# A change to a kernel

A Trainium2 kernel in raw Bass. Each change is traced through the code before it is run; then its result is given, and at the end why.

## The inputs

From the reference program:

~~~python
kernel_name = 'mk_conv_preact_d2_conv_nchw256_r4_9e6244'
_drawn_inputs = setup_inputs
def setup_inputs(seed: int=0):
    np.random.seed(seed)
    _w = jnp.asarray
    def _rec_inputs():
        import jax
        import jax.numpy as jnp
        _gk = jax.random.key(seed)
        x = -0.000125 + 0.9999 * jax.random.normal(jax.random.fold_in(_gk, 1), (2, 64, 64, 64), jnp.float32)
        return x
    x = _rec_inputs()
    def _L0_conv_setup():
        import jax, jax.numpy as jnp
        import numpy as np
        B, N, D = (2, 64, 64)
        key = jax.random.key(seed)
        ks = jax.random.split(key, 9)
        s = 1.0 / np.sqrt(D)
        return {'pair_repr': jax.random.normal(ks[0], (B, N, N, D), dtype=jnp.float32), 'Wa': jax.random.uniform(ks[1], (D, D), jnp.float32, -s, s), 'ba': jax.random.uniform(ks[2], (D,), jnp.float32, -s, s), 'Wb': jax.random.uniform(ks[3], (D, D), jnp.float32, -s, s), 'bb': jax.random.uniform(ks[4], (D,), jnp.float32, -s, s), 'Wg': jax.random.uniform(ks[5], (D, D), jnp.float32, -s, s), 'bg': jax.random.uniform(ks[6], (D,), jnp.float32, -s, s), 'Wo': jax.random.uniform(ks[7], (D, D), jnp.float32, -s, s), 'bo': jax.random.uniform(ks[8], (D,), jnp.float32, -s, s)}
    _L0_conv_all = _L0_conv_setup()
    _L0_conv_in = {k: v for k, v in _L0_conv_all.items() if k in ('Wa', 'ba', 'Wb', 'bb', 'Wg', 'bg', 'Wo', 'bo')}
    del _L0_conv_all
    def _L1_conv_setup():
        import jax, jax.numpy as jnp
        import numpy as np
        from jax import lax
        B, C, H, W = (8, 64, 32, 32)
        KS = 4
        key = jax.random.key(seed)
        x = jax.random.normal(key, (B, C, H, W), dtype=jnp.float32)
        k1 = jnp.array([1.0, 3.0, 3.0, 1.0], dtype=jnp.float32)
        k2 = jnp.outer(k1, k1)
        k2 = k2 / k2.sum() * 4.0
        filt = jnp.broadcast_to(k2[None, None, :, :], (C, 1, KS, KS)).astype(jnp.float32)
        return {'x': x, 'filt': filt}
    _L1_conv_all = _L1_conv_setup()
    _L1_conv_in = {k: v for k, v in _L1_conv_all.items() if k in ('filt',)}
    del _L1_conv_all
    return {'x': x, 'L0_conv_Wa': _L0_conv_in['Wa'], 'L0_conv_ba': _L0_conv_in['ba'], 'L0_conv_Wb': _L0_conv_in['Wb'], 'L0_conv_bb': _L0_conv_in['bb'], 'L0_conv_Wg': _L0_conv_in['Wg'], 'L0_conv_bg': _L0_conv_in['bg'], 'L0_conv_Wo': _L0_conv_in['Wo'], 'L0_conv_bo': _L0_conv_in['bo'], 'L1_conv_filt': _L1_conv_in['filt']}
def setup_inputs(seed=0):
    import zlib
    import numpy as np
    out = dict(_drawn_inputs(seed))
    spreads = {}
    factors = {}
    for name, (base, spread) in spreads.items():
        noise = np.random.default_rng([zlib.crc32(name.encode()), seed]).standard_normal(out[name].shape)
        drawn = base * np.exp(spread * noise) if base else spread * noise
        out[name] = jnp.asarray(drawn.astype(out[name].dtype))
    for name, factor in factors.items():
        out[name] = (out[name] * factor).astype(out[name].dtype)
    return out
~~~

## The kernel

This version passes the check below. Lines that stand in the diff are not repeated here, as marked.

~~~python
import numpy as np
# ... lines 2 to 47 stand in the diff
            return ctx.enter_context(nc.sbuf_tensor(name, shape, fp32))
        def pb(name, shape):
            return ctx.enter_context(nc.psum_tensor(name, shape, fp32))
# ... lines 51 to 109 stand in the diff
        a_done, abd_ready = sem("a_done"), sem("abd_ready")
        b_done, bsb_ready = sem("b_done"), sem("bsb_ready")
# ... lines 112 to 125 stand in the diff
            load_slab(0)
            sp.dma_start(par[:, 0:MASKS], params[:, 0:MASKS]).then_inc(masks_in, 16)
            load_nat(0)
            load_nat(1)
            sp.dma_start(par[:, MASKS:], params[:, MASKS:]).then_inc(params_in, 16)
            for w in range(1, WAVES):
# ... lines 132 to 180 stand in the diff
            normalise(1, range(GP, 2 * GP))
            inverse_root(1, 0, XJOBS[1])
            pool.wait_ge(params_in, 16)
            for g in range(GROUPS):
# ... lines 185 to 197 stand in the diff
        def _(act):
            act.wait_ge(half_set, 1)
            nc.scalar.activation(warm[:], half[:, 0:1], ACT.Sigmoid)
            act.wait_ge(scal_ready, 1)
# ... lines 202 to 208 stand in the diff
                nc.scalar.activation(rt[:, g, :], ps_t[:], ACT.Copy).then_inc(rt_ready, 1)
            def a_out(g):
                act.wait_ge(a_done, g + 1)
                if g >= 2:
                    act.wait_ge(ab_done, g - 1)
                src = ps_a[:].rearrange("p (c t j) -> p c t j", c=CH, t=2)
                for p2 in range(2):
                    for i2 in range(2):
                        last = nc.scalar.activation(
                            abd[64 * i2:64 * i2 + 64, g % 2, :, p2, i2, :],
                            src[64 * p2:64 * p2 + 64, :, i2, :], ACT.Identity,
                            bias=bcol[64 * p2:64 * p2 + 64, 0:1])
# ... lines 221 to 247 stand in the diff
            def link(ins):
                steps[0] += 1
                ins.then_inc(dve_step, 1)
                dve.wait_ge(dve_step, steps[0])
            products = [0]
# ... lines 253 to 402 stand in the diff
                    pe.wait_ge(norm_act, 1)
                pe.wait_ge(norm_pool, g + 1)
                if g >= 1:
                    pe.wait_ge(rt_ready, g)
                for c in range(CH):
                    p = g * GP + 2 * c
                    last = nc.tensor.transpose(ps_t[:, c * 128:(c + 1) * 128],
                                               xn[:, p:p + 2, :].rearrange("p n d -> p (n d)"), ident)
                last.then_inc(t_done, 1)
            def product_a(g):
                pe.wait_ge(rt_ready, g + 1)
                if g >= 1:
                    pe.wait_ge(abd_ready, g)
                nc.tensor.matmul(ps_a[:], W_A, rt[:, g, :], start=True, stop=True).then_inc(a_done, 1)
            def product_b(g):
                if g >= 1:
                    pe.wait_ge(bsb_ready, g)
                for c in range(CH):
                    last = nc.tensor.matmul(ps_b[:, c * 128:(c + 1) * 128], rt[:, g, c * 128:(c + 1) * 128], W_B,
                                            start=True, stop=True)
                last.then_inc(b_done, 1)
            def product_g(g):
                if g >= 1:
                    pe.wait_ge(gate_ready, g)
                nc.tensor.matmul(ps_g[:], W_G, rt[:, g, :], start=True, stop=True).then_inc(g_done, 1)
            def product_ab(g):
                pe.wait_ge(abd_ready, g + 1)
                pe.wait_ge(bsb_ready, g + 1)
                if g >= 1:
                    pe.wait_ge(zt_ready, g)
                for c in range(CH):
# ... lines 434 to 498 stand in the diff
            for n, a in arrays.items()]
    out = nc.dram_tensor("out", arrays["x"].shape, mybir.dt.float32, kind="ExternalOutput").ap()
    preact_pair_mix_blur(nc, *args, out)
    return _run(nc, [arrays], core_ids=[0]).results[0]["out"]
~~~

## The check

Each version is built for the chip and then run in the instruction-level simulator with its race detector on. The run must end, and the outputs must be finite and agree with the reference within bounds. A version can fail by a data race, a semaphore race, a deadlock, NaN or inf, wrong values, a read of memory that it has not written, or a refusal by the build. The simulator fills memory that was never written with NaN and refuses most reads of bytes that still belong to an earlier tile.

## Change 1, to the kernel above

~~~diff
--- before.py
+++ after.py
@@ -2,46 +2,45 @@
 import concourse.bass as bass
 from concourse import mybir
 from contextlib import ExitStack
-def shape_constants():
+BLOCKS = 8
+ROWS = 8
+CHUNKS = 8
+TAPS = 16
+def mask_columns():
     p = np.arange(128)
-    pair = (p % 32) // 2
-    ident = np.eye(128, dtype=np.float32)
-    average = (pair[:, None] == pair[None, :]).astype(np.float32) / 8
-    eighths = np.full((128, 128), 0.125, np.float32)
-    select = (pair[:, None] == np.arange(16)[None, :]).astype(np.float32)
-    return [average, eighths, select, ident]
-def parameter_rows(Wa, ba, Wb, bb, Wg, bg, Wo, bo, filt):
+    chunk = p // 16
+    average = (chunk[:, None] == chunk[None, :]) / 16.0
+    spread = np.full((128, 128), 1 / 16.0)
+    select = chunk[:, None] == np.arange(CHUNKS)[None, :]
+    last = p % BLOCKS == BLOCKS - 1
+    above = (p[:, None] == p[None, :] + 1) & ~last[None, :]
+    return [m.astype(np.float32) for m in (average, spread, select, np.eye(128), above, last[:, None])]
+def parameter_columns(Wa, ba, Wb, bb, Wg, bg, Wo, bo, filt):
     weights = np.zeros((128, 4, 128), np.float32)
     for n, m in enumerate((Wa, Wg, Wb, Wo)):
         weights[:64, n, :64] = m
         weights[64:, n, 64:] = m
     cols = np.tile(np.stack([ba, bg], axis=1), (2, 1))
     rows = np.tile(np.concatenate([bb, bo])[None, :], (128, 1))
-    taps = np.asarray(filt).reshape(2, 32, 16).transpose(1, 0, 2).reshape(32, 32)
-    return [weights.reshape(128, 512), cols, rows, np.tile(taps, (4, 1))]
+    taps = filt.reshape(2, CHUNKS, 2, 2, TAPS).transpose(1, 3, 0, 2, 4).reshape(16, 4 * TAPS)
+    return [weights.reshape(128, 512), cols, rows, np.repeat(taps, BLOCKS, axis=0)]
 def preact_pair_mix_blur(nc, x, params, out):
     fp32 = mybir.dt.float32
     ALU = mybir.AluOpType
     ACT = mybir.ActivationFunctionType
     B, C, H, D = x.shape
+    WP = 2 * CHUNKS
     PAIRS = B * C // 2
-    WAVES = 4
-    WP = PAIRS // WAVES
-    GP = 8
-    CH = GP // 2
+    WAVES = PAIRS // WP
+    CH = CHUNKS // 2
+    GP = 2 * CH
     GROUPS = PAIRS // GP
-    Q = 128 // (2 * WP)
-    ROWS = H // Q
-    SLABS = 2 * WP
     EPS = 1e-5
     x_nat = x.rearrange("b (g t) j d -> (t j) (b g) d", t=2)
-    mid = nc.dram_tensor("x1_scratch", (B, C, H, D), fp32, kind="Internal").ap()
-    mid_nat = mid.rearrange("b (g t) j d -> (t j) (b g) d", t=2)
-    def wave_of(t, w):
+    def slab_view(t, w, p2):
         b, h = divmod(w, WAVES // B)
-        return t[b, h * SLABS:(h + 1) * SLABS, :, :]
-    def slab_view(t, w):
-        return wave_of(t, w).rearrange("s (q r) d -> q s (r d)", q=Q)
+        return t[b, h * 2 * WP:(h + 1) * 2 * WP, :, :].rearrange(
+            "(c p t) (q r) d -> p c (t q) (r d)", p=2, t=2, q=BLOCKS)[p2]
     ctx = ExitStack()
     with ctx:
         def sb(name, shape):
@@ -51,59 +50,56 @@
         def sem(name):
             return ctx.enter_context(nc.semaphore(name))
         par = sb("par", [128, params.shape[1]])
-        ends = np.cumsum([0, 128, 128, WP, 128, 4 * 128, 2, 2 * D, 2 * 16]).tolist()
-        average, eighths, select, ident, wbd, bcol, brow, ftap = (
+        ends = np.cumsum([0, 128, 128, CHUNKS, 128, 128, 1, 4 * 128, 2, 2 * D, 4 * TAPS]).tolist()
+        average, spread, select, ident, above, last_block, wbd, bcol, brow, ftap = (
             par[:, a:b] for a, b in zip(ends, ends[1:]))
-        MASKS = ends[4]
+        MASKS = ends[6]
         W_A, W_G, W_B, W_O = (wbd[:, 128 * n:128 * n + 128] for n in range(4))
-        brow = brow.rearrange("p (n d) -> p n d", n=2)
-        ftap = ftap.rearrange("p (h k) -> p h k", h=2)
-        fsum = sb("fsum", [128, 2, 2])
-        xslab = sb("xslab", [128, WAVES, ROWS * D])
+        bb = brow[:, 0:D].rearrange("p (n d) -> p n d", n=1)
+        bo = brow[:, D:2 * D].rearrange("p (n d) -> p n d", n=1)
+        ftap = ftap.rearrange("p (n a b) -> p n a b", a=4, b=4)
+        own_taps = sb("own_taps", [128, 2, 2, 6])
+        xs = sb("xs", [128, WAVES, 2, ROWS, D])
         xnat = sb("xnat", [128, PAIRS, D])
         xn = sb("xn", [128, PAIRS, D])
-        xb = sb("xb", [128, PAIRS, D])
+        xb = sb("xb", [128, WAVES, 2, ROWS, D])
         rt = sb("rt", [128, GROUPS, CH * 128])
         abd = sb("abd", [128, 2, CH, 2, 2, 64])
-        bsb = sb("bsb", [128, GROUPS, CH, 128])
-        gate = sb("gate", [128, GROUPS, CH * 128])
-        zt = sb("zt", [128, GROUPS, CH * 128])
-        x1 = sb("x1", [128, PAIRS, D])
-        x1s = sb("x1s", [128, 2, ROWS + 1, D])
-        y = sb("y", [128, 2, ROWS, D])
-        stats = sb("stats", [128, 2, WAVES, 2, 6])
-        mv = sb("mv", [128, 2, WAVES, 2])
-        mean = sb("mean", [128, 2, WAVES])
-        dev = sb("dev", [128, 2, WAVES])
-        spread = sb("spread", [128, 2, WAVES])
-        veps = sb("veps", [128, 2, WAVES])
-        rstd = sb("rstd", [128, 2, WAVES])
-        nmr = sb("nmr", [128, 2, WAVES])
+        bsb = sb("bsb", [128, 2, CH, 128])
+        gate = sb("gate", [128, 2, CH * 128])
+        zt = sb("zt", [128, WAVES, ROWS, 128])
+        x1 = sb("x1", [128, WAVES, 2, ROWS + 1, D])
+        y = sb("y", [128, WAVES, 2, ROWS, D])
+        part = sb("part", [128, 2, WAVES, 2, 6])
+        mv = sb("mv", [128, 2, WAVES, 2, 2])
+        mean = sb("mean", [128, 2, WAVES, 2])
+        dev = sb("dev", [128, 2, WAVES, 2])
+        second = sb("second", [128, 2, WAVES, 2])
+        veps = sb("veps", [128, 2, WAVES, 2])
+        norm = sb("norm", [128, 2, WAVES, 2, 2])
+        sel = sb("sel", [128, WAVES * 4, CHUNKS])
+        scal = sb("scal", [128, WAVES, 2, 2, CHUNKS])
+        coef = sb("coef", [128, WAVES, 2, 6])
+        pad = sb("pad", [128, WAVES, 2])
+        half = sb("half", [128, 2 * WAVES])
         warm = sb("warm", [128, 1])
-        sel = sb("sel", [128, WAVES, 2, WP])
-        scal = sb("scal", [128, WAVES, 2, WP])
-        coef = sb("coef", [128, 2, 6])
-        half = sb("half", [128, WAVES])
         ps_t = pb("ps_t", [128, 512])
         ps_a = pb("ps_a", [128, 512])
         ps_b = pb("ps_b", [128, 512])
         ps_g = pb("ps_g", [128, 512])
         ps_ab = pb("ps_ab", [128, 512])
-        ps_o = pb("ps_o", [128, 512])
+        ps_o = pb("ps_o", [128, 1024])
         ps_s = pb("ps_s", [128, 512])
+        ps_stat = ps_s[:, 0:128]
+        ps_row = ps_o[:, 0:128]
         masks_in, params_in = sem("masks_in"), sem("params_in")
-        slab_in = [sem(f"slab_in{w}") for w in range(WAVES)]
+        xs_in = [sem(f"xs_in{w}") for w in range(WAVES)]
         nat_in = [sem(f"nat_in{g}") for g in range(GROUPS)]
-        mid_out = [sem(f"mid_out{w}") for w in range(WAVES)]
-        mid_in = [sem(f"mid_in{w}") for w in range(WAVES)]
-        stored = [sem(f"stored{w}") for w in range(WAVES)]
-        half_set = sem("half_set")
-        abd_zeroed = sem("abd_zeroed")
+        stored = sem("stored")
+        half_set, abd_zeroed = sem("half_set"), sem("abd_zeroed")
         dve_step = sem("dve_step")
-        to_stat = sem("to_stat")
-        stat_done = sem("stat_done")
-        veps_done, rstd_done = sem("veps_done"), sem("rstd_done")
-        scal_ready = sem("scal_ready")
+        to_stat, stat_done = sem("to_stat"), sem("stat_done")
+        veps_done, rstd_done, scal_ready = sem("veps_done"), sem("rstd_done"), sem("scal_ready")
         norm_pool, norm_dve, norm_act = sem("norm_pool"), sem("norm_dve"), sem("norm_act")
         xb_ready = sem("xb_ready")
         t_done, rt_ready = sem("t_done"), sem("rt_ready")
@@ -112,14 +108,20 @@
         g_done, gate_ready = sem("g_done"), sem("gate_ready")
         ab_done, zt_ready = sem("ab_done"), sem("zt_ready")
         o_done, x1_ready = sem("o_done"), sem("x1_ready")
+        row_done, row_ready = sem("row_done"), sem("row_ready")
         coef_ready, base_ready, y_ready = sem("coef_ready"), sem("base_ready"), sem("y_ready")
         block = ctx.enter_context(nc.Block())
         XJOBS = [range(0, 1), range(1, 2), range(2, WAVES)]
         POOL0, DVE0, ACT0 = range(0, 3), range(3, 6), range(6, 8)
+        def scalar_of(p, k):
+            w, n = divmod(p, WP)
+            return scal[:, w, k, n % 2, n // 2:n // 2 + 1]
         @block.sync
         def _(sp):
             def load_slab(w):
-                sp.dma_start(xslab[:, w, :], slab_view(x, w)).then_inc(slab_in[w], 16)
+                for p2 in range(2):
+                    sp.dma_start(xs[:, w, p2, :, :].rearrange("p r d -> p (r d)"),
+                                 slab_view(x, w, p2)).then_inc(xs_in[w], 16)
             def load_nat(g):
                 sp.dma_start(xnat[:, g * GP:(g + 1) * GP, :],
                              x_nat[:, g * GP:(g + 1) * GP, :]).then_inc(nat_in[g], 16)
@@ -132,49 +134,31 @@
                 load_slab(w)
                 load_nat(2 * w)
                 load_nat(2 * w + 1)
-            def store(w):
-                sp.wait_ge(y_ready, w + 1)
-                sp.dma_start(slab_view(out, w),
-                             y[:, w % 2, :, :].rearrange("p r d -> p (r d)")).then_inc(stored[w], 16)
             for w in range(WAVES):
-                for n in range(2):
-                    g = 2 * w + n
-                    sp.wait_ge(x1_ready, g + 1)
-                    sp.dma_start(mid_nat[:, g * GP:(g + 1) * GP, :],
-                                 x1[:, g * GP:(g + 1) * GP, :]).then_inc(mid_out[w], 16)
-                    if n == 0 and w >= 2:
-                        store(w - 2)
-                sp.wait_ge(mid_out[w], 32)
-                if w >= 2:
-                    sp.wait_ge(y_ready, w - 1)
-                rows = wave_of(mid, w)
-                for q in range(Q):
-                    n = ROWS + 1 if q < Q - 1 else ROWS
-                    sp.dma_start(x1s[q * SLABS:(q + 1) * SLABS, w % 2, 0:n, :],
-                                 rows[:, q * ROWS:q * ROWS + n, :]).then_inc(mid_in[w], 16)
-            for w in range(WAVES - 2, WAVES):
-                store(w)
-            for w in range(WAVES):
-                sp.wait_ge(stored[w], 16)
+                for p2 in range(2):
+                    sp.wait_ge(y_ready, 2 * w + p2 + 1)
+                    sp.dma_start(slab_view(out, w, p2),
+                                 y[:, w, p2, :, :].rearrange("p r d -> p (r d)")).then_inc(stored, 16)
+            sp.wait_ge(stored, 16 * 2 * WAVES)
         @block.gpsimd
         def _(pool):
             nc.gpsimd.memset(half[:], -0.5).then_inc(half_set, 1)
             pool.wait_ge(half_set, 1)
             def inverse_root(job, k, ws):
                 pool.wait_ge(veps_done, job + 1)
-                nc.gpsimd.tensor_tensor(rstd[:, k, ws.start:ws.stop], veps[:, k, ws.start:ws.stop],
-                                        half[:, 0:len(ws)], ALU.pow).then_inc(rstd_done, 1)
+                v = veps[:, k, ws.start:ws.stop, :].rearrange("p w n -> p (w n)")
+                nc.gpsimd.tensor_tensor(norm[:, k, ws.start:ws.stop, 0, :], v.rearrange("p (w n) -> p w n", n=2),
+                                        half[:, 0:2 * len(ws)].rearrange("p (w n) -> p w n", n=2),
+                                        ALU.pow).then_inc(rstd_done, 1)
             def normalise(g, pairs):
                 pool.wait_ge(nat_in[g], 16)
                 for p in pairs:
-                    w, n = divmod(p, WP)
-                    last = nc.gpsimd.tensor_scalar(xn[:, p, :], xnat[:, p, :], scal[:, w, 0, n:n + 1],
-                                                   scal[:, w, 1, n:n + 1], ALU.mult, ALU.add)
+                    last = nc.gpsimd.tensor_scalar(xn[:, p, :], xnat[:, p, :], scalar_of(p, 0), scalar_of(p, 1),
+                                                   ALU.mult, ALU.add)
                 last.then_inc(norm_pool, 1)
-            def add_bo(g):
-                nc.gpsimd.tensor_tensor(
-                    xb[:, g * GP:(g + 1) * GP, :], xnat[:, g * GP:(g + 1) * GP, :],
-                    brow[:, 1:2, :].broadcast_to([128, GP, D]), ALU.add).then_inc(xb_ready, 1)
+            def add_bo(w, p2):
+                nc.gpsimd.tensor_tensor(xb[:, w, p2, :, :], xs[:, w, p2, :, :],
+                                        bo.broadcast_to([128, ROWS, D]), ALU.add).then_inc(xb_ready, 1)
             inverse_root(0, 0, XJOBS[0])
             pool.wait_ge(scal_ready, 1)
             normalise(0, POOL0)
@@ -185,13 +169,12 @@
                 if g + 2 < GROUPS:
                     pool.wait_ge(scal_ready, min((g + 2) // 2 + 1, 3))
                     normalise(g + 2, range((g + 2) * GP, (g + 3) * GP))
-                add_bo(g)
+                pool.wait_ge(xs_in[g // 2], 32)
+                add_bo(g // 2, g % 2)
                 if g == 0:
                     inverse_root(2, 0, XJOBS[2])
-                if g == 4:
-                    inverse_root(3, 1, range(0, 1))
-                if g == 6:
-                    inverse_root(4, 1, range(1, 2))
+                if g in (3, 5):
+                    inverse_root(3 + (g - 3) // 2, 1, range((g - 3) // 2, (g - 3) // 2 + 1))
             for w in range(2, WAVES):
                 inverse_root(3 + w, 1, range(w, w + 1))
         @block.scalar
@@ -202,7 +185,7 @@
             act.wait_ge(nat_in[0], 16)
             for p in ACT0:
                 last = nc.scalar.activation(xn[:, p, :], xnat[:, p, :], ACT.Identity,
-                                            bias=scal[:, 0, 1, p:p + 1], scale=scal[:, 0, 0, p:p + 1])
+                                            bias=scalar_of(p, 1), scale=scalar_of(p, 0))
             last.then_inc(norm_act, 1)
             def transposed_out(g):
                 act.wait_ge(t_done, g + 1)
@@ -221,27 +204,37 @@
                 last.then_inc(abd_ready, 1)
             def gate_out(g):
                 act.wait_ge(g_done, g + 1)
-                nc.scalar.activation(gate[:, g, :], ps_g[:], ACT.Sigmoid,
+                if g >= 2:
+                    act.wait_ge(zt_ready, g - 1)
+                nc.scalar.activation(gate[:, g % 2, :], ps_g[:], ACT.Sigmoid,
                                      bias=bcol[:, 1:2]).then_inc(gate_ready, 1)
+            def row_out(w):
+                act.wait_ge(row_done, w + 1)
+                act.wait_ge(to_stat, 3 * 3 + 2 * w + 2)
+                for p2 in range(2):
+                    nc.scalar.activation(x1[:, w, p2, ROWS, :], ps_row[:, p2 * D:(p2 + 1) * D], ACT.Identity,
+                                         bias=pad[:, w, p2:p2 + 1]).then_inc(row_ready, 1)
             def filter_base(w):
                 act.wait_ge(coef_ready, w + 1)
-                if w >= 2:
-                    act.wait_ge(stored[w - 2], 16)
-                nc.scalar.activation(y[:, w % 2, :, :], x1s[:, w % 2, 0:ROWS, :], ACT.Identity,
-                                     bias=coef[:, w % 2, 4:5], scale=coef[:, w % 2, 0:1]).then_inc(base_ready, 1)
+                for p2 in range(2):
+                    nc.scalar.activation(y[:, w, p2, :, :], x1[:, w, p2, 0:ROWS, :], ACT.Identity,
+                                         bias=coef[:, w, p2, 4:5], scale=coef[:, w, p2, 0:1]).then_inc(base_ready, 1)
             act.wait_ge(params_in, 16)
             act.wait_ge(abd_zeroed, 1)
             transposed_out(0)
             for g in range(GROUPS + 1):
-                if g >= 5 and g % 2 == 1:
-                    filter_base((g - 5) // 2)
                 if g < GROUPS:
                     a_out(g)
+                    if g >= 4 and g % 2 == 0:
+                        filter_base((g - 4) // 2)
                     gate_out(g)
                 if g + 1 < GROUPS:
                     transposed_out(g + 1)
-            for w in range(WAVES - 2, WAVES):
-                filter_base(w)
+                if g >= 3 and g % 2 == 1:
+                    row_out((g - 3) // 2)
+            filter_base(WAVES - 2)
+            row_out(WAVES - 1)
+            filter_base(WAVES - 1)
         @block.vector
         def _(dve):
             steps = [0]
@@ -253,150 +246,200 @@
             def product_done():
                 products[0] += 1
                 dve.wait_ge(stat_done, products[0])
-            def partition_stats(k, w, src):
-                for n in range(2):
-                    last = nc.vector.bn_stats(stats[:, k, w, n, :], src[:, n * 512:(n + 1) * 512])
+            def partition_stats(k, ws, src):
+                for w in ws:
+                    for p2 in range(2):
+                        last = nc.vector.bn_stats(part[:, k, w, p2, :], src(w, p2).rearrange("p r d -> p (r d)"))
                 link(last)
-                return nc.vector.bn_aggr(mv[:, k, w, :], stats[:, k, w, :, :].rearrange("p a b -> p (a b)"))
+                for w in ws:
+                    for p2 in range(2):
+                        last = nc.vector.bn_aggr(mv[:, k, w, p2, :], part[:, k, w, p2, :])
+                last.then_inc(to_stat, 1)
             def group_stats(k, ws):
                 s = slice(ws.start, ws.stop)
-                n = len(ws)
+                n = 2 * len(ws)
+                ps = ps_stat[:, 0:n].rearrange("p (w n) -> p w n", n=2)
                 product_done()
-                link(nc.vector.tensor_copy(mean[:, k, s], ps_s[:, 0:n]))
-                link(nc.vector.tensor_tensor(dev[:, k, s], mv[:, k, s, 0], mean[:, k, s], ALU.subtract))
-                link(nc.vector.tensor_tensor(dev[:, k, s], dev[:, k, s], dev[:, k, s], ALU.mult))
-                nc.vector.tensor_tensor(spread[:, k, s], dev[:, k, s], mv[:, k, s, 1], ALU.add).then_inc(to_stat, 1)
+                link(nc.vector.tensor_copy(mean[:, k, s, :], ps))
+                link(nc.vector.tensor_tensor(dev[:, k, s, :], mv[:, k, s, :, 0], mean[:, k, s, :], ALU.subtract))
+                link(nc.vector.tensor_tensor(dev[:, k, s, :], dev[:, k, s, :], dev[:, k, s, :], ALU.mult))
+                if k == 1:
+                    nc.vector.tensor_scalar(pad[:, ws.start, :], mean[:, 1, ws.start, :], last_block, None, ALU.mult)
+                nc.vector.tensor_tensor(second[:, k, s, :], dev[:, k, s, :], mv[:, k, s, :, 1],
+                                        ALU.add).then_inc(to_stat, 1)
+            def group_variance(k, ws):
+                s = slice(ws.start, ws.stop)
                 product_done()
-                nc.vector.tensor_scalar_add(veps[:, k, s], ps_s[:, 0:n], EPS).then_inc(veps_done, 1)
+                nc.vector.tensor_scalar_add(veps[:, k, s, :],
+                                            ps_stat[:, 0:2 * len(ws)].rearrange("p (w n) -> p w n", n=2),
+                                            EPS).then_inc(veps_done, 1)
             def minus_mean_rstd(job, k, ws):
                 s = slice(ws.start, ws.stop)
                 dve.wait_ge(rstd_done, job + 1)
-                link(nc.vector.scalar_tensor_tensor(nmr[:, k, s], mean[:, k, s], -1.0, rstd[:, k, s],
+                link(nc.vector.scalar_tensor_tensor(norm[:, k, s, 1, :], mean[:, k, s, :], -1.0, norm[:, k, s, 0, :],
                                                     ALU.mult, ALU.mult))
-            def select_pairs(ws):
+            def x_stats(ws):
                 for w in ws:
-                    nc.vector.tensor_scalar(sel[:, w, 0, :], select, rstd[:, 0, w:w + 1], None, ALU.mult)
-                    last = nc.vector.tensor_scalar(sel[:, w, 1, :], select, nmr[:, 0, w:w + 1], None, ALU.mult)
-                last.then_inc(to_stat, 1)
+                    dve.wait_ge(xs_in[w], 32)
+                partition_stats(0, ws, lambda w, p2: xs[:, w, p2, :, :])
+            def x_scalars(job):
+                ws = XJOBS[job]
+                minus_mean_rstd(job, 0, ws)
+                n = 4 * len(ws)
+                dve.wait_ge(masks_in, 16)
+                nc.vector.tensor_tensor(
+                    sel[:, 0:n, :],
+                    norm[:, 0, ws.start:ws.stop, :, :].rearrange("p w k (n o) -> p (w k n) o", o=1)
+                    .broadcast_to([128, n, CHUNKS]),
+                    select.rearrange("p (o c) -> p o c", o=1).broadcast_to([128, n, CHUNKS]),
+                    ALU.mult).then_inc(to_stat, 1)
             def scalars_out(ws):
                 product_done()
-                n = len(ws) * 2 * WP
-                nc.vector.tensor_copy(scal[:, ws.start:ws.stop, :, :].rearrange("p w k n -> p (w k n)"),
-                                      ps_s[:, 0:n]).then_inc(scal_ready, 1)
+                n = len(ws) * 4 * CHUNKS
+                nc.vector.tensor_copy(scal[:, ws.start:ws.stop, :, :, :].rearrange("p w k n c -> p (w k n c)"),
+                                      ps_stat[:, 0:n]).then_inc(scal_ready, 1)
             def b_out(g):
                 dve.wait_ge(b_done, g + 1)
+                if g >= 2:
+                    dve.wait_ge(ab_done, g - 1)
                 nc.vector.tensor_tensor(
-                    bsb[:, g, :, :].rearrange("p c (t l) -> p (c t) l", t=2),
+                    bsb[:, g % 2, :, :].rearrange("p c (t l) -> p (c t) l", t=2),
                     ps_b[:].rearrange("p (n l) -> p n l", l=D),
-                    brow[:, 0:1, :].broadcast_to([128, GP, D]), ALU.add).then_inc(bsb_ready, 1)
+                    bb.broadcast_to([128, GP, D]), ALU.add).then_inc(bsb_ready, 1)
             def z_out(g):
                 dve.wait_ge(gate_ready, g + 1)
                 dve.wait_ge(ab_done, g + 1)
-                nc.vector.tensor_tensor(zt[:, g, :], ps_ab[:], gate[:, g, :], ALU.mult).then_inc(zt_ready, 1)
-            def x1_out(g):
-                dve.wait_ge(o_done, g + 1)
-                dve.wait_ge(xb_ready, g + 1)
                 nc.vector.tensor_tensor(
-                    x1[:, g * GP:(g + 1) * GP, :], ps_o[:].rearrange("p (n e) -> p n e", e=D),
-                    xb[:, g * GP:(g + 1) * GP, :], ALU.add).then_inc(x1_ready, 1)
+                    zt[:, g // 2, :, 64 * (g % 2):64 * (g % 2 + 1)].rearrange("p r n -> p n r"),
+                    ps_ab[:].rearrange("p (n r) -> p n r", r=ROWS),
+                    gate[:, g % 2, :].rearrange("p (n r) -> p n r", r=ROWS), ALU.mult).then_inc(zt_ready, 1)
+            def x1_out(w, n):
+                dve.wait_ge(o_done, 2 * w + n + 1)
+                if n == 0:
+                    dve.wait_ge(xb_ready, 2 * w + 2)
+                rows = slice(n * ROWS // 2, (n + 1) * ROWS // 2)
+                nc.vector.tensor_tensor(
+                    x1[:, w, :, rows, :].rearrange("p n r d -> p r n d"),
+                    ps_o[:, 512 * n:512 * n + 512].rearrange("p (r n d) -> p r n d", n=2, d=D),
+                    xb[:, w, :, rows, :].rearrange("p n r d -> p r n d"), ALU.add).then_inc(x1_ready, 1)
             def filter_stats(w):
-                dve.wait_ge(mid_in[w], 16 * Q)
-                partition_stats(1, w, x1s[:, w % 2, 0:ROWS, :].rearrange("p r d -> p (r d)")).then_inc(to_stat, 1)
+                dve.wait_ge(x1_ready, 2 * w + 2)
+                partition_stats(1, range(w, w + 1), lambda w, p2: x1[:, w, p2, 0:ROWS, :])
             def filter_coefs(w):
-                h, r = w % 2, w % 2
                 minus_mean_rstd(3 + w, 1, range(w, w + 1))
-                nc.vector.tensor_copy(x1s[(Q - 1) * SLABS:128, r, ROWS, :],
-                                      mean[(Q - 1) * SLABS:128, 1, w:w + 1].broadcast_to([SLABS, D]))
-                nc.vector.tensor_scalar(coef[:, r, 4:6], fsum[:, h, :], nmr[:, 1, w:w + 1], None, ALU.mult)
-                taps = ftap[:, h, :].rearrange("p (a b) -> p a b", a=4)[:, 1:4:2, 1:4:2]
-                link(nc.vector.tensor_scalar(coef[:, r, 0:4].rearrange("p (a b) -> p a b", a=2), taps,
-                                             rstd[:, 1, w:w + 1], None, ALU.mult))
-                nc.vector.tensor_scalar_add(coef[:, r, 0:1], coef[:, r, 0:1], 1.0).then_inc(coef_ready, 1)
-            def filter_tap(w, n):
-                r = w % 2
-                whole, left, edge = y[:, r, :, :], y[:, r, :, 0:D - 1], y[:, r, :, D - 1:D]
-                here, below = x1s[:, r, 0:ROWS, :], x1s[:, r, 1:ROWS + 1, :]
+                h = w % 2
+                for k, cols in ((1, slice(4, 6)), (0, slice(0, 4))):
+                    n = cols.stop - cols.start
+                    last = nc.vector.tensor_tensor(
+                        coef[:, w, :, cols], own_taps[:, h, :, cols],
+                        norm[:, 1, w, k, :].rearrange("p (n o) -> p n o", o=1).broadcast_to([128, 2, n]), ALU.mult)
+                link(last)
+                nc.vector.tensor_scalar_add(coef[:, w, :, 0:1], coef[:, w, :, 0:1], 1.0).then_inc(coef_ready, 1)
+            def filter_tap(w, p2, n):
+                yw, c = y[:, w, p2, :, :], coef[:, w, p2, :]
+                left, edge = yw[:, :, 0:D - 1], yw[:, :, D - 1:D]
+                here, below = x1[:, w, p2, 0:ROWS, :], x1[:, w, p2, 1:ROWS + 1, :]
                 if n == 0:
-                    dve.wait_ge(base_ready, w + 1)
-                    link(nc.vector.scalar_tensor_tensor(left, here[:, :, 1:D], coef[:, r, 1:2], left,
-                                                        ALU.mult, ALU.add))
+                    dve.wait_ge(base_ready, 2 * w + p2 + 1)
+                    nc.vector.tensor_scalar(edge, edge, c[:, 5:6], None, ALU.add)
+                    link(nc.vector.scalar_tensor_tensor(left, here[:, :, 1:D], c[:, 1:2], left, ALU.mult, ALU.add))
                 elif n == 1:
-                    link(nc.vector.tensor_scalar(edge, edge, coef[:, r, 5:6], None, ALU.add))
-                    link(nc.vector.scalar_tensor_tensor(whole, below, coef[:, r, 2:3], whole, ALU.mult, ALU.add))
+                    dve.wait_ge(row_ready, 2 * w + p2 + 1)
+                    link(nc.vector.scalar_tensor_tensor(yw, below, c[:, 2:3], yw, ALU.mult, ALU.add))
                 else:
-                    nc.vector.scalar_tensor_tensor(left, below[:, :, 1:D], coef[:, r, 3:4], left, ALU.mult,
+                    nc.vector.scalar_tensor_tensor(left, below[:, :, 1:D], c[:, 3:4], left, ALU.mult,
                                                    ALU.add).then_inc(y_ready, 1)
             for r in range(2):
                 nc.vector.memset(abd[0:64, r, :, :, 1, :], 0.0)
                 last = nc.vector.memset(abd[64:128, r, :, :, 0, :], 0.0)
             last.then_inc(abd_zeroed, 1)
-            def x_stats(ws):
-                for w in ws:
-                    dve.wait_ge(slab_in[w], 16)
-                    last = partition_stats(0, w, xslab[:, w, :])
-                last.then_inc(to_stat, 1)
-            def x_scalars(job):
-                minus_mean_rstd(job, 0, XJOBS[job])
-                select_pairs(XJOBS[job])
             x_stats(XJOBS[0])
             group_stats(0, XJOBS[0])
-            dve.wait_ge(masks_in, 16)
+            group_variance(0, XJOBS[0])
             x_scalars(0)
             scalars_out(XJOBS[0])
             dve.wait_ge(scal_ready, 1)
             dve.wait_ge(nat_in[0], 16)
             for p in DVE0:
-                last = nc.vector.tensor_scalar(xn[:, p, :], xnat[:, p, :], scal[:, 0, 0, p:p + 1],
-                                               scal[:, 0, 1, p:p + 1], ALU.mult, ALU.add)
+                last = nc.vector.tensor_scalar(xn[:, p, :], xnat[:, p, :], scalar_of(p, 0), scalar_of(p, 1),
+                                               ALU.mult, ALU.add)
             last.then_inc(norm_dve, 1)
             x_stats(XJOBS[1])
             dve.wait_ge(params_in, 16)
-            for h in range(2):
-                taps = ftap[:, h, :].rearrange("p (a b) -> p a b", a=4)[:, 1:4:2, 1:4:2]
-                nc.vector.tensor_reduce(fsum[:, h, 0:1], taps, mybir.AxisListType.XY, ALU.add)
-                link(nc.vector.tensor_reduce(fsum[:, h, 1:2], taps[:, :, 1:2], mybir.AxisListType.XY, ALU.add))
-                link(nc.vector.tensor_scalar(fsum[:, h, 1:2], fsum[:, h, 1:2], -1.0, None, ALU.mult))
+            for n in range(4):
+                h, p2 = divmod(n, 2)
+                nc.vector.tensor_copy(own_taps[:, h, p2, 0:4].rearrange("p (a b) -> p a b", b=2),
+                                      ftap[:, n, 1:4:2, 1:4:2])
+                nc.vector.tensor_reduce(own_taps[:, h, p2, 4:5], ftap[:, n, 1:4:2, 1:4:2],
+                                        mybir.AxisListType.XY, ALU.add)
+                last = nc.vector.tensor_reduce(own_taps[:, h, p2, 5:6], ftap[:, n, 1:4:2, 3:4],
+                                               mybir.AxisListType.XY, ALU.add)
+            link(last)
+            link(nc.vector.tensor_scalar(own_taps[:, :, :, 5:6], own_taps[:, :, :, 5:6], -1.0, None, ALU.mult))
             for g in range(GROUPS + 1):
+                stat_w = (g - 3) // 2 if g >= 3 and g % 2 == 1 else None
+                tap_w = (g - 4) // 2 if g >= 4 and g % 2 == 0 else None
                 if g == 1:
                     x_stats(XJOBS[2])
-                if g >= 4 and g % 2 == 0:
-                    filter_stats((g - 4) // 2)
-                if g >= 5 and g % 2 == 1:
-                    filter_tap((g - 5) // 2, 0)
+                if stat_w is not None:
+                    filter_stats(stat_w)
+                if tap_w is not None:
+                    filter_coefs(tap_w)
                 if g < GROUPS:
                     b_out(g)
                 if g <= 1:
                     group_stats(0, XJOBS[g + 1])
-                if g >= 4 and g % 2 == 0:
-                    group_stats(1, range((g - 4) // 2, (g - 4) // 2 + 1))
-                if g >= 5 and g % 2 == 1:
-                    filter_tap((g - 5) // 2, 1)
-                if g >= 1:
-                    x1_out(g - 1)
+                    group_variance(0, XJOBS[g + 1])
+                if tap_w is not None and g < GROUPS:
+                    filter_tap(tap_w, 0, 0)
+                    filter_tap(tap_w, 0, 1)
+                if stat_w is not None:
+                    group_stats(1, range(stat_w, stat_w + 1))
+                if g >= 2 and g % 2 == 0:
+                    x1_out(g // 2 - 1, 0)
+                    if tap_w is not None and g < GROUPS:
+                        filter_tap(tap_w, 0, 2)
+                    x1_out(g // 2 - 1, 1)
                 if g <= 1:
                     x_scalars(g + 1)
-                if g >= 4 and g % 2 == 0:
-                    filter_coefs((g - 4) // 2)
                 if g < GROUPS:
+                    if tap_w is not None:
+                        filter_tap(tap_w, 1, 0)
                     z_out(g)
+                    if tap_w is not None:
+                        filter_tap(tap_w, 1, 1)
+                        filter_tap(tap_w, 1, 2)
                 if g <= 1:
                     scalars_out(XJOBS[g + 1])
-                if g >= 5 and g % 2 == 1:
-                    filter_tap((g - 5) // 2, 2)
-            for w in range(WAVES - 2, WAVES):
-                if w == WAVES - 1:
-                    filter_stats(w)
-                    group_stats(1, range(w, w + 1))
-                    filter_coefs(w)
+                if stat_w is not None:
+                    group_variance(1, range(stat_w, stat_w + 1))
+            w = WAVES - 1
+            filter_stats(w)
+            group_stats(1, range(w, w + 1))
+            for p2 in range(2):
                 for n in range(3):
-                    filter_tap(w, n)
+                    filter_tap(w - 1, p2, n)
+                if p2 == 0:
+                    group_variance(1, range(w, w + 1))
+            filter_coefs(w)
+            for p2 in range(2):
+                for n in range(3):
+                    filter_tap(w, p2, n)
         @block.tensor
         def _(pe):
             stat = [0]
             def stat_product(lhs, rhs, n):
                 stat[0] += 1
                 pe.wait_ge(to_stat, stat[0])
-                nc.tensor.matmul(ps_s[:, 0:n], lhs, rhs, start=True, stop=True).then_inc(stat_done, 1)
+                nc.tensor.matmul(ps_stat[:, 0:n], lhs, rhs, start=True, stop=True).then_inc(stat_done, 1)
+            def stats_of(k, ws, step):
+                s, n = slice(ws.start, ws.stop), 2 * len(ws)
+                if step == 0:
+                    stat_product(average, mv[:, k, s, :, 0], n)
+                elif step == 1:
+                    stat_product(average, second[:, k, s, :], n)
+                else:
+                    stat_product(spread, sel[:, 0:2 * n, :].rearrange("p n c -> p (n c)"), 2 * n * CHUNKS)
             def transposes(g):
                 if g == 0:
                     pe.wait_ge(norm_dve, 1)
@@ -434,65 +477,61 @@
                     for p2 in range(2):
                         last = nc.tensor.matmul(
                             ps_ab[64 * p2:64 * p2 + 64, c * 128:(c + 1) * 128],
-                            bsb[:, g, c, 64 * p2:64 * p2 + 64],
+                            bsb[:, g % 2, c, 64 * p2:64 * p2 + 64],
                             abd[:, g % 2, c, p2, :, :].rearrange("p t j -> p (t j)"), start=True, stop=True)
                 last.then_inc(ab_done, 1)
-            def product_o(g):
-                pe.wait_ge(zt_ready, g + 1)
-                if g >= 1:
-                    pe.wait_ge(x1_ready, g)
-                for c in range(CH):
-                    last = nc.tensor.matmul(ps_o[:, c * 128:(c + 1) * 128], zt[:, g, c * 128:(c + 1) * 128], W_O,
-                                            start=True, stop=True)
-                last.then_inc(o_done, 1)
-            def stats_of(k, ws, part):
-                s = slice(ws.start, ws.stop)
-                if part == 0:
-                    stat_product(average, mv[:, k, s, 0], len(ws))
-                elif part == 1:
-                    stat_product(average, spread[:, k, s], len(ws))
-                else:
-                    stat_product(eighths, sel[:, s, :, :].rearrange("p w k n -> p (w k n)"), len(ws) * 2 * WP)
+            def product_o(w):
+                pe.wait_ge(zt_ready, 2 * w + 2)
+                if w >= 1:
+                    pe.wait_ge(row_ready, 2 * w)
+                for r in range(ROWS):
+                    last = nc.tensor.matmul(ps_o[:, r * 128:(r + 1) * 128],
+                                            zt[:, w, r, :], W_O, start=True, stop=True)
+                    if r % (ROWS // 2) == ROWS // 2 - 1:
+                        last.then_inc(o_done, 1)
+            def rows_below(w):
+                pe.wait_ge(x1_ready, 2 * w + 2)
+                nc.tensor.matmul(ps_row, above, x1[:, w, :, 0, :], start=True, stop=True).then_inc(row_done, 1)
             pe.wait_ge(masks_in, 16)
-            for part in range(3):
-                stats_of(0, XJOBS[0], part)
+            for step in range(3):
+                stats_of(0, XJOBS[0], step)
             transposes(0)
             pe.wait_ge(params_in, 16)
-            for g in range(GROUPS + 1):
-                wave = range((g - 4) // 2, (g - 4) // 2 + 1)
-                if g < GROUPS:
-                    product_a(g)
-                    product_b(g)
-                    product_g(g)
+            for g in range(GROUPS):
+                stat_w = range((g - 3) // 2, (g - 3) // 2 + 1) if g >= 3 and g % 2 == 1 else None
+                product_a(g)
+                product_b(g)
+                product_g(g)
                 if g <= 1:
                     stats_of(0, XJOBS[g + 1], 0)
+                if stat_w:
+                    stats_of(1, stat_w, 0)
                 if g + 1 < GROUPS:
                     transposes(g + 1)
                 if g <= 1:
                     stats_of(0, XJOBS[g + 1], 1)
-                if g >= 4 and g % 2 == 0:
-                    stats_of(1, wave, 0)
-                if g >= 1:
-                    product_o(g - 1)
-                if g >= 4 and g % 2 == 0:
-                    stats_of(1, wave, 1)
-                if g < GROUPS:
-                    product_ab(g)
+                if g >= 2 and g % 2 == 0:
+                    product_o(g // 2 - 1)
+                product_ab(g)
                 if g <= 1:
                     stats_of(0, XJOBS[g + 1], 2)
-            wave = range(WAVES - 1, WAVES)
-            stats_of(1, wave, 0)
-            stats_of(1, wave, 1)
+                if stat_w:
+                    stats_of(1, stat_w, 1)
+                    rows_below(stat_w.start)
+            w = WAVES - 1
+            product_o(w)
+            stats_of(1, range(w, w + 1), 0)
+            stats_of(1, range(w, w + 1), 1)
+            rows_below(w)
 def kernel(x, L0_conv_Wa, L0_conv_ba, L0_conv_Wb, L0_conv_bb, L0_conv_Wg, L0_conv_bg, L0_conv_Wo, L0_conv_bo,
            L1_conv_filt):
     import concourse.bacc as _bacc
     from concourse.bass_utils import run_bass_kernel_spmd as _run
-    c = np.ascontiguousarray
+    given = [np.asarray(a) for a in (L0_conv_Wa, L0_conv_ba, L0_conv_Wb, L0_conv_bb, L0_conv_Wg, L0_conv_bg,
+                                     L0_conv_Wo, L0_conv_bo, L1_conv_filt)]
     arrays = {
         "x": np.ascontiguousarray(x),
-        "params": np.ascontiguousarray(np.concatenate(
-            shape_constants() + parameter_rows(L0_conv_Wa, L0_conv_ba, L0_conv_Wb, L0_conv_bb, L0_conv_Wg,
-                                               L0_conv_bg, L0_conv_Wo, L0_conv_bo, L1_conv_filt), axis=1)),
+        "params": np.ascontiguousarray(np.concatenate(mask_columns() + parameter_columns(*given), axis=1)),
     }
     nc = _bacc.Bacc("TRN2", target_bir_lowering=False, num_devices=1)
     args = [nc.dram_tensor(n, a.shape, mybir.dt.from_np(a.dtype), kind="ExternalInput").ap()
~~~

### Trace

1. Hunks, in order.
 - Constants and host code: new masks `average`, `spread`, `above`, `last`; filter columns reordered.
 - Layout: `slab_view` gains `p2`; the DRAM scratch is removed.
 - Buffers: `bsb` and `gate` get two slots. `zt`, `x1`, `y` and `coef` are per wave. `ps_o` takes two banks, with `ps_row` aliasing its first.
 - Semaphores: `xs_in`, one `stored`, `row_done`, `row_ready`.
 - Sync: two loads per wave, and stores only. The mid round trip is gone.
 - Pool: `norm`, `scalar_of`, `add_bo(w, p2)`, `inverse_root` at g=3 and 5.
 - ACT: `gate_out` wait, `row_out`, `filter_base` split by p2.
 - DVE: stats per p2, `pad`, transposed `z_out`, half-wave `x1_out`, new tap schedule.
 - PE: `product_o(w)`, `rows_below`, stats at odd g.

2. Space. PAIRS=64, WP=16, WAVES=4, GROUPS=8, CH=4. Seven buffers of 16384 B make 114688; `x1` is 18432; `abd`, `bsb` and `gate` make 16384; `par` is 1227×4=4908. The total is about 154 KB, far below the limit. PSUM takes six one-bank tensors plus `ps_o` with two, which is 8 banks exactly.

3. Parameter columns. The ends are 0, 128, 256, 264, 392, 520, 521, so `MASKS = ends[6]` is 521 and the first DMA covers all six masks. Taps: `reshape(2, CHUNKS, 2, 2, TAPS)` reads a channel as 32h+4c+2p2+t. The transpose and `np.repeat(..., BLOCKS)` put it at partition 16c+8t+q, with column n=2h+p2. `slab_view` uses the same partition order. The source has three dimensions against a 2-D slab, as the removed `q s (r d)` view had; both hold 128×512 elements in the same order.

4. Do the scalars reach the right pair? In-wave pair n is 2c+p2. `sel` rows are (w k n) and its columns are c. `spread` sums 16 equal entries times 1/16, giving chunk c's value. `scalar_of` reads `scal[:, w, k, n % 2, n // 2]`, which is p2 then c. Job 2 has 8 rows by 8 columns, 64 of 128 columns. `sel` is rewritten only after the previous `scalars_out` waited for its product.

5. Does the new `zt` layout match the residual? A `ps_ab` column is 128c4+64t+8q+r. With r=8 innermost, n=16c4+8t+q, and adding 64*(g%2) gives partition 16c+8t+q. `product_o` uses `zt[:, w, r, :]` as stationary, so its output has that partition and column 128r+64p2+e. `x1_out(w,n)` reads rows 4n to 4n+3 from bank n as (r n d). This agrees with `xb`, built from `xs`. Operands have three free dimensions, with one PSUM input.

6. Stat counters. `to_stat` gets three per x job, 9 in all, then two per wave. PE takes jobs 0, 1, 2 and then waves at g=3, 5, 7 and after the loop; DVE follows the same sequence. For w=0, `row_out` waits for 9+0+2=11, the increment on `second`. The `pad` write precedes that instruction on DVE, whose queue is strict FIFO by the Trainium skill (TensorE page). For w=3 the value is 17, the final increment. `ps_stat` is rewritten for `second` after the linked mean copy, and for the next wave after `group_variance`.

7. Can `ps_row` clobber `ps_o`? `rows_below(w)` waits `x1_ready` 2w+2, so both banks have been drained. `product_o(w)` for w≥1 waits `row_ready` 2w: 2, 4, 6, the two increments of each earlier `row_out`. While PE fills bank 1, DVE reads bank 0, a different bank. That meets the Trainium skill's PSUM rule on keeping engines in different banks.

8. Double buffers. `gate_out(2)` waits `zt_ready` 1, after `z_out(0)`. `b_out(2)` waits `ab_done` 1, after PE read slot 0. At g=7 these are 6 and 6, covering group 5's slot. `zt` and `y` are never reused, so removing the old `stored[w - 2]` wait leaves no WAR there.

9. Is there a wait cycle at g=3 and 4? DVE g=3: `filter_stats(0)` needs `x1_ready` 2 from g=2, and `group_stats` needs PE's step 0, issued before `transposes(4)`. `z_out(3)` needs `product_ab(3)`, issued before step 1. Pool then runs `inverse_root(3)` after `normalise(5)` and `add_bo(1,1)`. ACT finishes `row_out(0)` at g=3, since PE's `rows_below(0)` ends g=3. PE g=4 `product_o(1)` needs `row_ready` 2, then available. DVE g=4 has `rstd_done` 4 for `filter_coefs(0)`. ACT issues `a_out(4)` and then `filter_base(0)`, so `base_ready` 1 comes before `filter_tap(0,0,0)` needs it. No cycle forms.

10. The tail. DVE g=8 does `filter_coefs(2)` (`rstd_done` 6, from Pool after its loop, fed by `veps_done` 6 from g=7) and `x1_out(3,·)`. PE's last `product_o(3)` needs `zt_ready` 8 and `row_ready` 6; ACT gave the latter at g=7. After `group_stats(3)`, taps of wave 2 need `base_ready` 5 and 6, then `group_variance` feeds `rstd_done` 7, `filter_coefs(3)` and `filter_base(3)`. `row_out(3)` needs `row_done` 4. `y_ready` reaches 8 and `stored` 128, matching Sync.

11. Filter arithmetic. As lhsT, `above[k,m]` is 1 for k=m+1 unless block m is last, so row 8 is the next block's row 0. The last block gets 0 plus mean, which cancels after normalising like an out-of-range zero. Elsewhere `pad` is mean×0. Coef column 5 carries minus the right-tap sum times -mean·rstd and corrects the edge. The edge and left updates are disjoint; links order both before the whole-tile tap. Row 8 is read only after `row_ready` 2w+p2+1.

12. Does PE accept `x1[:, w, :, 0, :]` (2×64) against `ps_row` (128)? The counts agree and the moving operand can be strided; `mv[:, k, s, :, 0]` is alike. Whether the builder insists on equal ranks is not in the printed lines, and the Trainium skill does not say. This remains a residual risk.

13. Load semaphores: each `xs_in[w]` collects two DMAs and is waited only at 32, the full count. Pool waits for it before `add_bo`, and `params_in` before `bo`. `own_taps` is completed by two links before use.

14. Weighing: no race, cycle or layout error was found. The riskiest new access is the `ps_row` alias of `ps_o` bank 0, closed by `pe.wait_ge(x1_ready, 2 * w + 2)` and `pe.wait_ge(row_ready, 2 * w)`. The forecast is a pass, with a build refusal over operand shapes as the main doubt.

Verdict before the run: it passes the check (chance of passing: 82 in 100).

### Result

The version passed the check.

## Why change 1 passed

A near version failed with a data race:

~~~text
PsumBankConflict: PSUM bank conflict (core 0): DVE READ(ps_s) and the earlier PE WRITE(ps_s) both use PSUM bank 7, partitions 0-31, and nothing orders them: the earlier instruction is PE instruction #96 and engine DVE is only synchronized with PE instructions through #95.
Prior Instruction I-792 :  PE Matmult wait:S[x1_ready]>=2 out=[dt.float32@ps_s_set+128:[[512, 128], [1, 128]]] in=[dt.float32@x1_set:[[4608, 128], [576, 2], [1, 64]], dt.float32@par_set+392:[[1227, 128], [1, 128]]] start_tensor_calc=True stop_tensor_calc=True tile_size=(128, 128) tile_position=(0, 0)  update:S[row_done]++1
[cut]
~~~

From that version to this one:

~~~diff
--- before.py
+++ after.py
@@ -91,5 +91,6 @@
         ps_o = pb("ps_o", [128, 1024])
         ps_s = pb("ps_s", [128, 512])
-        ps_stat, ps_row = ps_s[:, 0:128], ps_s[:, 128:256]
+        ps_stat = ps_s[:, 0:128]
+        ps_row = ps_o[:, 0:128]
         masks_in, params_in = sem("masks_in"), sem("params_in")
         xs_in = [sem(f"xs_in{w}") for w in range(WAVES)]
@@ -483,5 +484,5 @@
                 pe.wait_ge(zt_ready, 2 * w + 2)
                 if w >= 1:
-                    pe.wait_ge(x1_ready, 2 * w)
+                    pe.wait_ge(row_ready, 2 * w)
                 for r in range(ROWS):
                     last = nc.tensor.matmul(ps_o[:, r * 128:(r + 1) * 128],
@@ -491,6 +492,4 @@
             def rows_below(w):
                 pe.wait_ge(x1_ready, 2 * w + 2)
-                if w >= 1:
-                    pe.wait_ge(row_ready, 2 * w)
                 nc.tensor.matmul(ps_row, above, x1[:, w, :, 0, :], start=True, stop=True).then_inc(row_done, 1)
             pe.wait_ge(masks_in, 16)
~~~

The weak point is `rows_below(w)`, which the change adds.

In the near version `ps_row` was `ps_s[:, 128:256]`, in the bank of `ps_stat`. PE issues `rows_below(w)` right after statistics step 1. `group_variance` on DVE waits for that product through `stat_done` and then reads `ps_s`. The message shows a `ps_row` write (PE #96, incrementing `row_done`) beside a DVE read of `ps_s`, ordered only through PE #95. The reader is likely `group_variance`. The columns differ, but the bank is the same. The rule is in the message and in the Trainium skill's PSUM page: two engines must be kept apart by bank × quadrant, not by address.

This version has `ps_row = ps_o[:, 0:128]`. `pe.wait_ge(x1_ready, 2 * w + 2)` puts the write after both DVE reads of `ps_o` for that wave. `row_done` orders the ACT read after the write. `pe.wait_ge(row_ready, 2 * w)` in `product_o` keeps the next wave out of that bank until ACT has read it. The near version's extra wait in `rows_below` is then implied: `x1_ready` at 2w+2 needs `product_o(w)`, which already waited on `row_ready`. A chip run is not run.

The trace in hindsight. The forecast was right. Step 7 decided it: both waits and the values 2, 4, 6 recount correctly. It did not compare the alternative of a shared `ps_s` bank.

Step 10 is false in one order: "taps of wave 2 need `base_ready` 5 and 6, then `group_variance`". The code runs `group_variance` under `if p2 == 0`, between the two halves, so only the half needing `base_ready` 5 precedes it. No cycle follows from this.

Step 12 rested on unseen builder behaviour. The pass settles its build doubt: the 2×64 operand against 128 output columns is accepted.

To carry over. When a change puts a new matmul output into an existing PSUM bank, list every other engine's read or write of that bank × quadrant, whatever its columns, and find what orders each one before or after the write, and before the bank's next reuse.
